# A change to a kernel

A Trainium2 kernel in raw Bass. Each change is traced through the code before it is run; then its result is given, and at the end why.

## The inputs

From the reference program:

~~~python
kernel_name = 'mk_seq_preln_d1_jaxref_r8_2ebc8a'
_drawn_inputs = setup_inputs
def setup_inputs(seed: int=0):
    np.random.seed(seed)
    _w = jnp.asarray
    def _L0_attn_setup():
        import jax, jax.numpy as jnp
        import numpy as np
        HIDDEN = 256
        N_HEADS = 16
        HEAD_DIM = HIDDEN // N_HEADS
        def rotate_half(x):
            x1, x2 = jnp.split(x, 2, axis=-1)
            return jnp.concatenate([-x2, x1], axis=-1)
        key = jax.random.key(seed)
        k0, k1, k2, k3, k4 = jax.random.split(key, 5)
        B, S = (1, 256)
        scale = 1.0 / np.sqrt(HIDDEN)
        return {'hidden_states': jax.random.normal(k0, (B, S, HIDDEN), dtype=jnp.float32), 'Wq': jax.random.normal(k1, (HIDDEN, HIDDEN), dtype=jnp.float32) * scale, 'Wk': jax.random.normal(k2, (HIDDEN, HIDDEN), dtype=jnp.float32) * scale, 'Wv': jax.random.normal(k3, (HIDDEN, HIDDEN), dtype=jnp.float32) * scale, 'Wo': jax.random.normal(k4, (HIDDEN, HIDDEN), dtype=jnp.float32) * scale, 'gate': jnp.zeros((1, N_HEADS, 1, 1), dtype=jnp.float32)}
    _L0_attn_in = _L0_attn_setup()
    def _L0_ffn_setup():
        import jax, jax.numpy as jnp
        import numpy as np
        B, S, D, H = (4, 256, 256, 1024)
        def fwht(x):
            orig_shape = x.shape
            n = orig_shape[-1]
            x = x.reshape(-1, n)
            h = 1
            while h < n:
                xb = x.reshape(-1, n // (2 * h), 2, h)
                a = xb[:, :, 0, :]
                b = xb[:, :, 1, :]
                x = jnp.stack([a + b, a - b], axis=2).reshape(-1, n)
                h *= 2
            scale = jnp.asarray(1.0 / np.sqrt(n), dtype=x.dtype)
            return (x * scale).reshape(orig_shape)
        key = jax.random.key(seed)
        kx, k1, k2, k3 = jax.random.split(key, 4)
        x = jax.random.normal(kx, (B, S, D), dtype=jnp.float32)
        W1 = jax.random.normal(k1, (H, D), dtype=jnp.float32) * (1.0 / np.sqrt(D))
        W2 = jax.random.normal(k2, (D, H), dtype=jnp.float32) * (1.0 / np.sqrt(H))
        W3 = jax.random.normal(k3, (H, D), dtype=jnp.float32) * (1.0 / np.sqrt(D))
        return {'x': x, 'W1': W1, 'W2': W2, 'W3': W3}
    _L0_ffn_in = _L0_ffn_setup()
    _d = {'L0_attn_hidden_states': _L0_attn_in['hidden_states'], 'L0_attn_Wq': _L0_attn_in['Wq'], 'L0_attn_Wk': _L0_attn_in['Wk'], 'L0_attn_Wv': _L0_attn_in['Wv'], 'L0_attn_Wo': _L0_attn_in['Wo'], 'L0_attn_gate': _L0_attn_in['gate'], 'L0_ffn_W1': _L0_ffn_in['W1'], 'L0_ffn_W2': _L0_ffn_in['W2'], 'L0_ffn_W3': _L0_ffn_in['W3']}
    _x0 = _d['L0_attn_hidden_states']
    _d['L0_attn_hidden_states'] = jax.random.normal(jax.random.fold_in(jax.random.key(seed), 1), (4, 256, 256), dtype=_x0.dtype)
    del _x0
    return _d
def setup_inputs(seed=0):
    import zlib
    import numpy as np
    out = dict(_drawn_inputs(seed))
    spreads = {'L0_attn_gate': (0.0, 2.0)}
    factors = {}
    for name, (base, spread) in spreads.items():
        noise = np.random.default_rng([zlib.crc32(name.encode()), seed]).standard_normal(out[name].shape)
        drawn = base * np.exp(spread * noise) if base else spread * noise
        out[name] = jnp.asarray(drawn.astype(out[name].dtype))
    for name, factor in factors.items():
        out[name] = (out[name] * factor).astype(out[name].dtype)
    return out
~~~

## The kernel

This version passes the check below. Parts that the changes do not touch are left out, as marked.

~~~python
from contextlib import ExitStack
import numpy as np
import concourse.bass as bass
from concourse import mybir
F32 = mybir.dt.float32
F32R = mybir.dt.float32r
ALU = mybir.AluOpType
ACT = mybir.ActivationFunctionType
AX = mybir.AxisListType
P = 128
NB, S, D = 4, 256, 256
NH, HD = 16, 16
FF = 1024
TT = S // P
DC = D // P
FC = FF // P
NG = NH // 4
HH = NH // DC
STRIP = 32
VW = HD + 1
MAXROW = 64
EPS = 1e-5
SCALE = HD ** -0.5
C_ID, C_HAD, C_COS, C_SIN, C_MASK = 0, P, 2 * P, 2 * P + S, 2 * P + 2 * S
NCONST = C_MASK + HH
def shape_constants():
# ... lines 27 to 32 left out
    inv_freq = inv_freq.reshape(HH, HD).T.reshape(P)
    angle = inv_freq[:, None] * np.arange(S, dtype=np.float32)[None, :]
    c = np.zeros((P, NCONST), np.float32)
    c[:, C_ID:C_ID + P] = np.eye(P)
    c[:, C_HAD:C_HAD + P] = 1 - 2 * parity
    c[:, C_COS:C_COS + S] = np.cos(angle)
# ... lines 39 to 44 stand in the diff
            return ctx.enter_context(nc.sbuf_tensor(name, shape, dt))
        def sem(name):
# ... lines 47 to 56 stand in the diff
        xs = sb("xs", [P, NB, TT, D])
        cst = sb("cst", [P, NCONST])
        ident = cst[:, C_ID:C_ID + P]
        had = cst[:, C_HAD:C_HAD + P]
        cos2 = cst[:, C_COS:C_COS + S].unsqueeze(1).broadcast_to([P, 2, S])
        sin2 = cst[:, C_SIN:C_SIN + S].unsqueeze(1).broadcast_to([P, 2, S])
        mask = cst[:, C_MASK:C_MASK + HH].unsqueeze(2).broadcast_to([P, HH, VW])
        wide_raw = sb("wide_raw", [P, 2, DC, FF])
        narrow_raw = sb("narrow_raw", [P, 2048])
# ... lines 66 to 73 stand in the diff
        w13_hi = sb("w13_hi", [P, 2, DC, FF], F32R)
# ... lines 75 to 81 stand in the diff
        rstd = sb("rstd", [P, TT])
        mhalf = sb("mhalf", [P, TT])
        xn = sb("xn", [P, TT, D])
        hT_hi = sb("hT_hi", [P, DC, S], F32R)
        hT_lo = sb("hT_lo", [P, DC, S], F32R)
        h2T_hi = sb("h2T_hi", [P, DC, S], F32R)
# ... lines 88 to 90 left out
        roped = sb("roped", [P, DC, 2, S])
        part_hi = sb("part_hi", [P, DC, 2, S], F32R)
        part_lo = sb("part_lo", [P, DC, 2, S], F32R)
        feat = sb("feat", [P, DC, 2, S])
        q_stack = sb("q_stack", [P, NH, S], F32R)
# ... lines 96 to 134 stand in the diff
        ROUNDS = range(-1, NB + 1)
        def chunk(b, c):
# ... lines 137 to 146 stand in the diff
            if has(r - 1):
                LN_ORDER.append((2, r - 1))
            if has(r + 2):
                LN_ORDER.append((1, r + 2))
        LN = {key: n for n, key in enumerate(LN_ORDER)}
        def xn_read(n):
            which, b = LN_ORDER[n]
            return (hT_ps if which == 1 else h2T_ps), b + 1
        def butterfly(engine, s):
# ... lines 156 to 160 left out
            src, dst = ((w2_raw, w2_b), (w2_b, w2_raw), (w2_raw, w2_b))[s]
# ... lines 162 to 165 left out
        def _(sp):
# ... lines 167 to 169 left out
            for m, w in enumerate((wqT, wkT)):
                sp.dma_start(wqkv_raw[:, m], w.rearrange("(c p) n -> p c n", p=P)).then_inc(wqkv_in[m], 16)
            sp.dma_start(xs[:, 1], xv(x, 1)).then_inc(x_in[1], 16)
            for m, w in enumerate((w1T, w3T)):
                sp.dma_start(wide_raw[:, m], w.rearrange("(c p) n -> p c n", p=P)).then_inc(w13_in[m], 16)
            sp.wait_ge(wqkv_hi_s, 3)
            sp.wait_ge(wqkv_lo_s, 3)
# ... lines 177 to 191 stand in the diff
                    for m, s in slots:
                        sp.dma_start((q_stack, k_stack)[m][HD * s:HD * s + HD, HH * c:HH * c + HH, :].bitcast(F32),
                                     src[:, c, m, :].bitcast(F32)).then_inc(stack_in[c], 16)
            def load_max(b):
                sp.wait_ge(nm_lo_s, b + 1)
                sp.dma_start(q_stack[MAXROW + 1:MAXROW + 2, :, :].rearrange("o h (t n) -> o (h t) n", t=TT).bitcast(F32),
# ... lines 198 to 213 left out
        def _(act):
# ... lines 215 to 219 left out
            for m in range(3):
                act.wait_ge(wqkv_in[m], 16)
                act.activation(wqkv_hi[:, m], wqkv_raw[:, m], ACT.Copy).then_inc(wqkv_hi_s, 1)
            def evac_hT(b):
# ... lines 224 to 226 left out
                act.activation(hT_hi[:], misc_bank[0][:], ACT.Copy).then_inc(hT_hi_s, 1)
# ... lines 228 to 234 stand in the diff
                if b < 2:
                    act.wait_ge(v_const, 4)
                else:
                    act.wait_ge(pv_group, NG * (b - 1))
                act.activation(v_strips[b % 2][:, :, :, 0:HD],
                               v_bank[b][:].rearrange("p t (h e) -> p t h e", e=HD), ACT.Copy).then_inc(v_sb, 1)
# ... lines 241 to 243 left out
            def evac_kfT(b):
                act.wait_ge(kfT_ps, b + 1)
# ... lines 246 to 258 stand in the diff
                    act.wait_ge(maxrow_in, 32 * b)
                act.activation(nmT_hi[:], pv_bank[0:TT * NH, 0, 0:P], ACT.Copy, scale=-1.0).then_inc(nm_hi_s, 1)
                act.wait_ge(nm_hi_s, b + 1)
                act.dma_start(q_stack[MAXROW:MAXROW + 1, :, :].rearrange("o h (t n) -> o (h t) n", t=TT).bitcast(F32),
                              nmT_hi[:].bitcast(F32)).then_inc(maxrow_in, 16)
            def exp_head(b, h):
                act.wait_ge(exp_ps, NH * b + h + 1)
                if NH * b + h >= 8:
# ... lines 267 to 281 stand in the diff
                    act.wait_ge(up_ps, FC * b)
                act.activation(h2T_hi[:], pv_bank[:], ACT.Copy).then_inc(h2T_hi_s, 1)
# ... lines 284 to 304 left out
            def evac_hadamard(u):
                act.wait_ge(had_ps, u + 1)
                act.activation(w2_raw[:, 2 * u:2 * u + 2, :], exp_bank[u % 2][:], ACT.Copy, scale=1.0 / 64).then_inc(had_sb, 1)
            def split_w2():
                act.wait_ge(fly, 6)
                act.activation(w2_hi[:], w2_b, ACT.Copy).then_inc(w2_hi_s, 1)
            evac_hT(0)
            for m in range(2):
# ... lines 313 to 319 stand in the diff
                    split_parts(r + 1, 0)
                if r == 0:
                    evac_hadamard(2)
                    evac_hadamard(3)
                if has(r - 2):
# ... lines 325 to 333 left out
                if r < 0:
# ... lines 335 to 337 left out
                    evac_kfT(0)
# ... lines 339 to 341 left out
                ffn_step(chunk(r - 1, 1))
# ... lines 343 to 351 stand in the diff
                        exp_head(r, h)
                    if h in (2, 6, 12):
                        ffn_step(chunk(r - 1, {2: 4, 6: 5, 12: 6}[h]))
                    if h == 5 and has(r + 1):
# ... lines 356 to 373 stand in the diff
        @block.gpsimd
        def _(pool):
            pool.memset(mhalf[:], -0.5).then_inc(mhalf_set, 1)
            pool.memset(q_stack[:].bitcast(F32), 0.0).then_inc(stack_zero, 1)
# ... lines 378 to 384 left out
            def rope_sums(b, c):
                pool.wait_ge(feat_s, b)
                pool.wait_ge(part_hi_s, DC * b)
                pool.wait_ge(part_lo_s, DC * b)
                pool.wait_ge(rope_prod, 4 * b + 2 * c + 2)
                pool.tensor_tensor(roped[:, c], prod[:, 2 * c], prod[:, 2 * c + 1],
                                   (ALU.subtract, ALU.add)[c]).then_inc(rope_sum, 1)
# ... lines 392 to 398 stand in the diff
                pool.tensor_scalar(elu, roped[:], 0.0, None, ALU.min).then_inc(neg_s, 1)
            def hid_low(n):
# ... lines 401 to 403 left out
                if n >= 3:
# ... lines 405 to 421 stand in the diff
            for r in range(0, NB + 1):
                if has(r + 1):
                    rope_sums(r + 1, 0)
                if has(r - 1):
                    ln_power(LN[(2, r - 1)])
# ... lines 427 to 437 left out
                for c in range(2, FC if r == NB else FC - 1):
# ... lines 439 to 446 stand in the diff
        @block.vector
        def _(dve):
# ... lines 449 to 455 stand in the diff
            def ln_statistics(n):
                which, b = LN_ORDER[n]
                if which == 1:
# ... lines 459 to 465 stand in the diff
                    dve.bn_stats(stats[:, tt, :], src[:, tt, :]).then_inc(ln_stats, 1)
                if n >= 1:
                    dve.wait_ge(ln_xn, TT * n)
                for tt in range(TT):
                    dve.wait_ge(ln_stats, TT * n + tt + 1)
# ... lines 471 to 475 left out
            def ln_normalise(n):
                which, b = LN_ORDER[n]
# ... lines 478 to 491 left out
            def row_maxima(b, heads):
                for h in heads:
                    n = NH * b + h
                    dve.wait_ge(score_ps, n + 1)
                    if h == 0 and b >= 1:
                        dve.wait_ge(maxT_ps, b)
                    dve.tensor_reduce(rowmax[:, h, :], score_bank[h % 2][:], AX.X, ALU.max).then_inc(rowmax_s, 1)
# ... lines 499 to 514 left out
            def first_negative_part():
                dve.wait_ge(rope_sum, DC)
                dve.tensor_scalar(elu, roped[:], 0.0, None, ALU.min).then_inc(neg_s, 1)
# ... lines 518 to 583 stand in the diff
                    dve.wait_ge(maxrow_in, 32 * b)
                dve.scalar_tensor_tensor(out=nmT_lo[:], in0=pv_bank[0:TT * NH, 0, 0:P], scalar=-1.0,
                                         in1=nmT_hi[:].bitcast(F32), op0=ALU.mult, op1=ALU.subtract).then_inc(nm_lo_s, 1)
# ... lines 587 to 629 left out
            row_maxima(0, (0, 1))
            memory_strips(0)
            for r in range(0, NB + 1):
# ... lines 633 to 647 stand in the diff
                    if h == 12:
                        ffn_gate(chunk(r - 1, 0))
                if has(r):
# ... lines 651 to 656 stand in the diff
                    ln_statistics(LN[(1, r + 2)])
# ... lines 658 to 660 left out
                if has(r + 2):
                    ln_normalise(LN[(1, r + 2)])
# ... lines 663 to 670 stand in the diff
                if has(r + 2):
                    low_hT(r + 2)
                ffn_gate(chunk(r - 1, 6))
# ... lines 674 to 685 stand in the diff
        def _(pe):
            free = {}
            def claim(bank):
                if bank.name in free:
                    pe.wait_ge(*free[bank.name])
                return bank
# ... lines 692 to 695 left out
            def transpose_rows(n):
                which, b = LN_ORDER[n]
# ... lines 698 to 702 left out
                for c in range(DC):
                    for tt in range(TT):
                        mm = pe.transpose(bank[:, c, tt * P:tt * P + P], xn[:, tt, c * P:c * P + P], ident)
                mm.then_inc(done, 1)
                free[bank.name] = (reader, b + 1)
            def project_qk(b, part):
# ... lines 709 to 716 left out
                cols = slice(c * P, c * P + P)
                for k in range(DC):
                    mm = three(bank[:, m, :], (wqkv_hi[:, m, k, cols], wqkv_lo[:, m, k, cols]),
# ... lines 720 to 723 left out
            def project_v(b, tt):
# ... lines 725 to 729 left out
                for k in range(DC):
                    mm = three(bank[:, tt, :], (hT_hi[:, k, rows], hT_lo[:, k, rows]),
                               (wqkv_hi[:, 2, k, :], wqkv_lo[:, 2, k, :]), k == 0, k == DC - 1)
                if tt == TT - 1:
                    mm.then_inc(v_ps, 1)
                free[bank.name] = (v_sb, b + 1)
# ... lines 736 to 752 stand in the diff
                    pe.wait_ge(maxrow_in, 32 * (b + 1))
                bank = claim(exp_bank[h % 2])
                for tt in range(TT):
                    mm = pe.matmul(bank[:, tt, :], k_stack[:, h, tt * P:tt * P + P], q_stack[:, h, :],
# ... lines 757 to 777 stand in the diff
                for tt in range(TT):
                    for c in range(DC):
                        mm = pe.transpose(bank[:, tt, c * P:c * P + P], feat[:, c, 1, tt * P:tt * P + P], ident)
                mm.then_inc(kfT_ps, 1)
                free[bank.name] = (kfT_sb, b + 1)
            def memory(b):
                pe.wait_ge(kfT_sb, b + 1)
                pe.wait_ge(v_sb, b + 1)
                bank = claim(misc_bank[0])
                for c in range(DC):
                    for tt in range(TT):
                        mm = pe.matmul(bank[:, c, 0:HH * VW], kfT[:, tt, c * P:c * P + P],
# ... lines 790 to 818 stand in the diff
                    return
                b, c = divmod(n, FC)
                if m == 0 and c == 0:
                    if b == 0:
                        pe.wait_ge(w13_hi_s, 2)
# ... lines 824 to 827 left out
                cols = slice(c * P, c * P + P)
# ... lines 829 to 833 left out
                for k in range(DC):
                    mm = pe.matmul(bank[:, m, :], w13_hi[:, m, k, cols], h2T_lo[:, k, :], start=False, stop=(k == DC - 1))
# ... lines 836 to 838 left out
            def ffn_down(n):
# ... lines 840 to 852 left out
                for tt in range(TT):
                    mm = pe.matmul(bank[:, tt, :], hid_lo[:, n % 3, tt * P:tt * P + P], w2_hi[:, c, :],
# ... lines 855 to 857 left out
            def hadamard(u):
# ... lines 859 to 861 left out
                for k in range(2):
                    mm = pe.matmul(bank[:, k, :], had, w2_raw[:, 2 * u + k, :], start=True, stop=True)
# ... lines 864 to 879 left out
            for r in range(0, NB + 1):
                for h in range(NH):
                    if has(r) and h >= 2:
                        scores(r, (h,))
                    if h < 4 and has(r + 1):
# ... lines 885 to 894 stand in the diff
                        transpose_rows(LN[(2, r - 1)])
# ... lines 896 to 899 left out
                    for i in UP_AT[h]:
# ... lines 901 to 908 stand in the diff
                ffn_down(chunk(r - 1, 1))
                for h in range(NH):
                    if has(r):
                        shifted_scores(r, h)
# ... lines 913 to 920 stand in the diff
                        ffn_down(chunk(r - 1, DOWN_IN_EXP[h]))
                if r == NB:
                    for m in range(2):
                        ffn_up(chunk(r - 1, 7), m)
# ... lines 925 to 937 stand in the diff
           L0_ffn_W1, L0_ffn_W2, L0_ffn_W3):
    import concourse.bacc as bacc
    from concourse.bass_utils import run_bass_kernel_spmd
    def turned(w):
# ... lines 942 to 948 stand in the diff
        "gate": gates,
# ... lines 950 to 958 left out
~~~

## The check

Each version is built for the chip and then run in the instruction-level simulator with its race detector on. The run must end, and the outputs must be finite and agree with the reference within bounds. A version can fail by a data race, a semaphore race, a deadlock, NaN or inf, wrong values, a read of memory that it has not written, or a refusal by the build. The simulator fills memory that was never written with NaN and refuses most reads of bytes that still belong to an earlier tile.

## Change 1, to the kernel above

~~~diff
--- before.py
+++ after.py
@@ -39,6 +39,11 @@
     c[:, C_SIN:C_SIN + S] = np.sin(angle)
     c[:, C_MASK:C_MASK + HH] = (i[:, None] % HH == np.arange(HH)[None, :])
     return c
+class Bank:
+    def __init__(self, name, ap):
+        self.name, self.ap = name, ap
+    def __getitem__(self, index):
+        return self.ap[index]
 def build(nc, x, wqT, wkT, wvT, woT, gate, w1T, w3T, w2T, const, out):
     with ExitStack() as ctx:
         def sb(name, shape, dt=F32):
@@ -47,10 +52,13 @@
             return ctx.enter_context(nc.semaphore(name))
         def bank(name):
             return ctx.enter_context(nc.psum_tensor(name, [P, 2, 256], F32))
+        def bank_pair(name):
+            return ctx.enter_context(nc.psum_tensor(name, [P, 2, 2, 256], F32))
         score_bank = [bank("score_bank0"), bank("score_bank1")]
         exp_bank = [bank("exp_bank0"), bank("exp_bank1")]
         pv_bank = bank("pv_bank")
-        misc_bank = [bank("misc_bank0"), bank("misc_bank1")]
+        misc_pair = bank_pair("misc_pair")
+        misc_bank = [Bank("misc_bank0", misc_pair[:, 0]), Bank("misc_bank1", misc_pair[:, 1])]
         qk_bank = misc_bank[::-1]
         down_bank = bank("down_bank")
         v_bank = (down_bank,) + (misc_bank[0],) * (NB - 1)
@@ -66,8 +74,6 @@
         wqkv_raw = narrow_raw[:, 0:3 * DC * D].rearrange("p (m c n) -> p m c n", m=3, c=DC)
         w2_raw = narrow_raw[:, :].rearrange("p (c n) -> p c n", c=FC)
         w2_b = wide_raw[:, 1, :, :].rearrange("p c (k n) -> p (c k) n", n=D)
-        den_cols = narrow_raw[:, 0:NG * S]
-        rden = narrow_raw[:, NG * S:]
         ffn_work = [wide_raw[:, 0, 0, 256 * k:256 * k + 256] for k in range(3)]
         wqkv_hi = sb("wqkv_hi", [P, 3, DC, D], F32R)
         wqkv_lo = sb("wqkv_lo", [P, 3, DC, D], F32R)
@@ -75,7 +81,7 @@
         w13_lo = sb("w13_lo", [P, 2, DC, FF], F32R)
         w2_hi = sb("w2_hi", [P, FC, D], F32R)
         w2_lo = sb("w2_lo", [P, FC, D], F32R)
-        wo = sb("wo", [P, NG, D])
+        wo = sb("wo", [P, DC, D])
         stats = sb("stats", [P, TT, 6])
         mv = sb("mv", [P, TT, 2])
         var_eps = sb("var_eps", [P, TT])
@@ -96,39 +102,45 @@
         k_stack = sb("k_stack", [P, NH, S], F32R)
         v_strips = [sb("v_strips0", [P, TT, NH, STRIP]), sb("v_strips1", [P, TT, NH, STRIP])]
         kfT = sb("kfT", [P, TT, D])
-        mem = sb("mem", [P, DC, HH, STRIP])
-        rowmax = sb("rowmax", [P, NH, TT])
+        mem = sb("mem", [P, DC, HH, VW])
+        rowmax_pad = sb("rowmax_pad", [P, P])
+        rowmax = rowmax_pad[:, 0:NH * TT].rearrange("p (h t) -> p h t", t=TT)
         nmT_hi = sb("nmT_hi", [TT * NH, P], F32R)
         nmT_lo = sb("nmT_lo", [TT * NH, P], F32R)
         prob = sb("prob", [P, 8, TT, S])
         att = sb("att", [P, NG, S])
-        lin = wide_raw[:, 0, 1, :].rearrange("p (g n) -> p g n", g=NG)
-        inv = sb("inv", [P, NG, S // STRIP])
-        ginv = sb("ginv", [P, NG, S // STRIP])
-        gcol = sb("gcol", [P, NG])
-        gexp = sb("gexp", [P, NG])
-        gsum = sb("gsum", [P, NG])
-        gate2 = sb("gate2", [P, 2, NG])
+        att_n = sb("att_n", [P, TT, P])
+        lin_n = wide_raw[:, 0, 1, 0:TT * D].rearrange("p (t n) -> p t n", t=TT)
+        comb = wide_raw[:, 0, 1, TT * D:2 * TT * D].rearrange("p (t n) -> p t n", t=TT)
+        combT = sb("combT", [P, DC, S])
+        lin_inv = sb("lin_inv", [P, TT, NH])
+        lin_wt = sb("lin_wt", [P, TT, NH])
+        att_inv = sb("att_inv", [P, TT, HH])
+        att_wt = sb("att_wt", [P, TT, HH])
+        gcol = sb("gcol", [P, NH])
+        gexp = sb("gexp", [P, NH])
+        gsum = sb("gsum", [P, NH])
+        gate2 = sb("gate2", [P, 2, NH])
         hid_hi = sb("hid_hi", [P, 3, S], F32R)
         hid_lo = sb("hid_lo", [P, 3, S], F32R)
         x_in = [sem(f"x_in{b}") for b in range(NB)]
         wqkv_in = [sem(f"w{m}_in") for m in "qkv"]
         w13_in = [sem("w1_in"), sem("w3_in")]
-        (const_in, w2_in, wo_in, gate_in, mhalf_set, wo_zero, stack_zero, k_zero, v_const, mem_zero, wqkv_hi_s, wqkv_lo_s, w13_hi_s, w1_lo_s, w3_lo_s,
+        (const_in, w2_in, wo_in, gate_in, pad_zero, mhalf_set, stack_zero, k_zero, v_const, wqkv_hi_s, wqkv_lo_s, w13_hi_s, w1_lo_s, w3_lo_s,
          had_ps, had_sb, fly, w2_hi_s, w2_lo_s, gate_exp, gate_s) = [sem(n) for n in (
-             "const_in w2_in wo_in gate_in mhalf_set wo_zero stack_zero k_zero v_const mem_zero wqkv_hi_s wqkv_lo_s w13_hi_s w1_lo_s w3_lo_s "
+             "const_in w2_in wo_in gate_in pad_zero mhalf_set stack_zero k_zero v_const wqkv_hi_s wqkv_lo_s w13_hi_s w1_lo_s w3_lo_s "
              "had_ps had_sb fly w2_hi_s w2_lo_s gate_exp gate_s").split()]
         (ln_stats, ln_mv, ln_ve, ln_rstd, ln_xn, hT_ps, hT_hi_s, hT_lo_s, h2T_ps, h2T_hi_s, h2T_lo_s) = [
             sem(n) for n in ("ln_stats ln_mv ln_ve ln_rstd ln_xn hT_ps hT_hi_s hT_lo_s h2T_ps h2T_hi_s h2T_lo_s").split()]
         (qk_ps, v_ps, v_sb, rope_prod, rope_sum, part_hi_s, part_lo_s, neg_s, elu_s, feat_s, kfT_ps,
-         kfT_sb, mem_ps, mem_sb, lin_ps, lin_sb) = [sem(n) for n in (
+         kfT_sb, mem_ps, mem_sb, lin_ps) = [sem(n) for n in (
              "qk_ps v_ps v_sb rope_prod rope_sum part_hi_s part_lo_s neg_s elu_s feat_s kfT_ps "
-             "kfT_sb mem_ps mem_sb lin_ps lin_sb").split()]
+             "kfT_sb mem_ps mem_sb lin_ps").split()]
         stack_in = [sem("stack_in0"), sem("stack_in1")]
-        (score_ps, rowmax_s, maxT_ps, nm_hi_s, nm_lo_s, maxrow_in, exp_ps, prob_s, pv_group, att_sb, dencol_s,
-         inv_s, ginv_s, rden_s, norm_att, norm_lin, comb_s, wo_ps, x2_s) = [sem(n) for n in (
-             "score_ps rowmax_s maxT_ps nm_hi_s nm_lo_s maxrow_in exp_ps prob_s pv_group att_sb dencol_s "
-             "inv_s ginv_s rden_s norm_att norm_lin comb_s wo_ps x2_s").split()]
+        (score_ps, rowmax_s, maxT_ps, nm_hi_s, nm_lo_s, maxrow_in, exp_ps, prob_s, pv_group, att_sb, lin_inv_s, lin_wt_s, lin_n_s,
+         attT_ps, att_inv_s, att_wt_s, att_n_s, comb_s, combT_ps, combT_sb, wo_ps, x2_s) = [sem(n) for n in (
+             "score_ps rowmax_s maxT_ps nm_hi_s nm_lo_s maxrow_in exp_ps prob_s pv_group att_sb lin_inv_s lin_wt_s lin_n_s "
+             "attT_ps att_inv_s att_wt_s att_n_s comb_s combT_ps combT_sb wo_ps x2_s").split()]
         (up_ps, tanh_s, gated_s, hid_s, hid_hi_s, hid_lo_s, down_ps, y_s, y_out) = [sem(n) for n in (
             "up_ps tanh_s gated_s hid_s hid_hi_s hid_lo_s down_ps y_s y_out").split()]
         block = ctx.enter_context(nc.Block())
@@ -137,10 +149,12 @@
             return FC * b + c if 0 <= b < NB else None
         def chunk_bank(n):
             return (exp_bank if n % FC in (7, 0, 1, 2) else score_bank)[n % 2]
+        def stack_count(b):
+            return 16 * (6 + 7 * b)
         def has(b):
             return 0 <= b < NB
-        PIECES = (slice(0, 2), slice(2, 3), slice(3, 4))
-        NP = len(PIECES)
+        def lin_view():
+            return misc_pair[:].rearrange("p t c n -> p (t c) n")[:, :, 0:HH * VW].rearrange("p a (h e) -> p a h e", e=VW)
         LN_ORDER = []
         LN_ORDER.append((1, 0))
         for r in ROUNDS:
@@ -177,15 +191,14 @@
             sp.dma_start(w2_raw, w2T.rearrange("(c p) n -> p c n", p=P)).then_inc(w2_in, 16)
             for b in range(2, NB):
                 sp.dma_start(xs[:, b], xv(x, b)).then_inc(x_in[b], 16)
-            sp.wait_ge(wo_zero, 1)
-            for j in range(4):
-                sp.dma_start(wo[STRIP * j:STRIP * j + HD, :, :],
-                             woT.rearrange("(g j e) n -> j e g n", j=4, e=HD)[j]).then_inc(wo_in, 16)
+            sp.dma_start(wo[:], woT.rearrange("(c p) n -> p c n", p=P)).then_inc(wo_in, 16)
             def load_stacks(b, c):
                 if b == 0:
                     sp.wait_ge(stack_zero, 2)
                 else:
                     sp.wait_ge(exp_ps, NH * (b - 1) + HH * (c + 1))
+                    sp.dma_start(q_stack[MAXROW:MAXROW + 2, HH * c:HH * c + HH, :].bitcast(F32),
+                                 k_stack[MAXROW + 2:MAXROW + 4, HH * c:HH * c + HH, :].bitcast(F32)).then_inc(stack_in[c], 16)
                 for src, ready, slots in ((part_hi, part_hi_s, ((0, 0), (0, 2), (1, 0), (1, 1))),
                                           (part_lo, part_lo_s, ((0, 1), (1, 2)))):
                     sp.wait_ge(ready, DC * b + c + 1)
@@ -228,7 +241,7 @@
             def split_parts(b, c):
                 act.wait_ge(rope_sum, DC * b + c + 1)
                 if b >= 1:
-                    act.wait_ge(stack_in[c], 96 * b)
+                    act.wait_ge(stack_in[c], stack_count(b - 1))
                 act.activation(part_hi[:, c], roped[:, c], ACT.Copy).then_inc(part_hi_s, 1)
             def evac_v(b):
                 act.wait_ge(v_ps, b + 1)
@@ -246,13 +259,6 @@
                 if b >= 1:
                     act.wait_ge(mem_ps, b)
                 act.activation(kfT[:], misc_bank[0][:], ACT.Copy).then_inc(kfT_sb, 1)
-            def evac_lin(b, u):
-                act.wait_ge(lin_ps, 2 * b + u + 1)
-                if b == 0:
-                    act.wait_ge(w1_lo_s, 1)
-                else:
-                    act.wait_ge(comb_s, NP * b)
-                act.activation(lin[:, 2 * u:2 * u + 2, :], misc_bank[u][:], ACT.Copy).then_inc(lin_sb, 1)
             def split_max(b):
                 act.wait_ge(maxT_ps, b + 1)
                 if b >= 1:
@@ -267,15 +273,15 @@
                     act.wait_ge(pv_group, (NH * b + h - 8) // 4 + 1)
                 act.activation(prob[:, h % 8], exp_bank[h % 2][:], ACT.Exp, scale=SCALE).then_inc(prob_s, 1)
             def evac_att(b, u):
-                gs = PIECES[u]
-                act.wait_ge(pv_group, NG * b + gs.stop)
+                act.wait_ge(pv_group, NG * b + 2 * u + 2)
+                if b >= 1:
+                    act.wait_ge(attT_ps, 2 * (b - 1) + u + 1)
+                act.activation(att[:, 2 * u:2 * u + 2, :], pv_bank[:], ACT.Copy).then_inc(att_sb, 1)
+            def evac_combT(b, u):
+                act.wait_ge(combT_ps, 2 * b + u + 1)
                 if b >= 1:
                     act.wait_ge(wo_ps, b)
-                src = (pv_bank[:], pv_bank[:, 0:1], misc_bank[1][:, 0:1])[u]
-                act.activation(att[:, gs, :], src, ACT.Copy).then_inc(att_sb, 1)
-            def evac_x2(b):
-                act.wait_ge(ln_stats, TT * (LN[(2, b)] + 1))
-                act.activation(xs[:, b], pv_bank[:], ACT.Copy).then_inc(x2_s, 1)
+                act.activation(combT[:, u, :], pv_bank[:, 0, :], ACT.Copy).then_inc(combT_sb, 1)
             def evac_h2T(b):
                 act.wait_ge(h2T_ps, b + 1)
                 if b >= 1:
@@ -313,7 +319,7 @@
                 split_wide(m)
             for r in ROUNDS:
                 if has(r - 1):
-                    evac_x2(r - 1)
+                    evac_combT(r - 1, 1)
                 if r < 0:
                     evac_v(0)
                 if has(r + 1):
@@ -343,9 +349,6 @@
                 if has(r):
                     split_max(r)
                 ffn_step(chunk(r - 1, 2))
-                if has(r):
-                    evac_lin(r, 0)
-                    evac_lin(r, 1)
                 ffn_step(chunk(r - 1, 3))
                 for h in range(NH):
                     if has(r):
@@ -356,18 +359,18 @@
                         exp_elu(r + 1)
                     if h == 8 and has(r + 2):
                         evac_hT(r + 2)
-                    if h == 11 and has(r):
+                    if h == 10 and has(r):
                         evac_att(r, 0)
+                    if h == 14 and has(r):
+                        evac_combT(r, 0)
                     if h == 15 and has(r - 1):
                         if r == NB:
                             ffn_tanh(chunk(r - 1, 7))
                         split_hid(chunk(r - 1, 6))
+                if has(r + 1):
+                    evac_kfT(r + 1)
                 if has(r):
                     evac_att(r, 1)
-                if has(r + 1):
-                    evac_kfT(r + 1)
-                if has(r):
-                    evac_att(r, 2)
                 if r == 0:
                     split_w2()
             split_hid(chunk(NB - 1, 7))
@@ -392,7 +395,7 @@
             def low_parts(b):
                 for c in range(DC):
                     pool.wait_ge(part_hi_s, DC * b + c + 1)
-                    pool.wait_ge(stack_in[c], 96 * b)
+                    pool.wait_ge(stack_in[c], stack_count(b - 1))
                     pool.tensor_tensor(part_lo[:, c], roped[:, c], part_hi[:, c].bitcast(F32), ALU.subtract).then_inc(part_lo_s, 1)
             def negative_part(b):
                 pool.wait_ge(rope_sum, DC * (b + 1))
@@ -405,17 +408,12 @@
                     pool.wait_ge(down_ps, n - 2)
                 pool.tensor_tensor(hid_lo[:, n % 3, :], ffn_work[n % 3], hid_hi[:, n % 3, :].bitcast(F32),
                                    ALU.subtract).then_inc(hid_lo_s, 1)
-            def norm_linear(b):
-                pool.wait_ge(rden_s, (NP + 1) * b + 1)
-                v = lin.rearrange("p g n -> p (g n)")
-                pool.tensor_tensor(v, v, rden, ALU.mult).then_inc(norm_lin, 1)
             ln_power(0)
             pool.memset(k_stack[:].bitcast(F32), 0.0).then_inc(k_zero, 1)
             pool.wait_ge(k_zero, 1)
             pool.memset(k_stack[MAXROW:MAXROW + 2].bitcast(F32), 1.0).then_inc(stack_zero, 1)
             pool.wait_ge(stack_zero, 2)
             ln_power(1)
-            pool.memset(wo[:], 0.0).then_inc(wo_zero, 1)
             for m, done in enumerate((w1_lo_s, w3_lo_s)):
                 pool.wait_ge(w13_hi_s, m + 1)
                 pool.tensor_tensor(w13_lo[:, m], wide_raw[:, m], w13_hi[:, m].bitcast(F32), ALU.subtract).then_inc(done, 1)
@@ -439,8 +437,6 @@
                     hid_low(chunk(r - 1, c))
                     if c == 3 and has(r + 2):
                         ln_power(LN[(1, r + 2)])
-                    if c == 4 and has(r):
-                        norm_linear(r)
                 if r == 0:
                     pool.wait_ge(w2_hi_s, 1)
                     pool.tensor_tensor(w2_lo[:], w2_b, w2_hi[:].bitcast(F32), ALU.subtract).then_inc(w2_lo_s, 1)
@@ -449,7 +445,7 @@
             def zeros_and_ones():
                 for k in range(2):
                     dve.memset(v_strips[k][:], 0.0).then_inc(v_const, 1)
-                dve.memset(mem[:], 0.0).then_inc(mem_zero, 1)
+                dve.memset(rowmax_pad[:, NH * TT:], 0.0).then_inc(pad_zero, 1)
                 dve.wait_ge(v_const, 2)
                 for k in range(2):
                     dve.memset(v_strips[k][:, :, :, HD:VW], 1.0).then_inc(v_const, 1)
@@ -459,7 +455,9 @@
                     dve.wait_ge(x_in[b], 16)
                 else:
                     dve.wait_ge(wo_ps, b + 1)
-                src = xs[:, b] if which == 1 else pv_bank
+                    dve.tensor_tensor(xs[:, b], xs[:, b], pv_bank[:], ALU.add).then_inc(x2_s, 1)
+                    dve.wait_ge(x2_s, b + 1)
+                src = xs[:, b]
                 if n >= 1:
                     dve.wait_ge(ln_mv, TT * n)
                 for tt in range(TT):
@@ -518,66 +516,62 @@
             def features(b):
                 dve.wait_ge(elu_s, b + 1)
                 if b >= 1:
-                    dve.wait_ge(lin_ps, 2 * b)
+                    dve.wait_ge(lin_ps, b)
                 dve.scalar_tensor_tensor(out=feat[:].rearrange("p c m n -> p (c m n)"),
                                          in0=roped[:].rearrange("p c m n -> p (c m n)"), scalar=1.0,
                                          in1=elu.rearrange("p c m n -> p (c m n)"),
                                          op0=ALU.add, op1=ALU.max).then_inc(feat_s, 1)
             def memory_strips(b):
                 dve.wait_ge(mem_ps, b + 1)
-                if b == 0:
-                    dve.wait_ge(mem_zero, 1)
-                else:
-                    dve.wait_ge(lin_ps, 2 * b)
+                if b >= 1:
+                    dve.wait_ge(lin_ps, b)
                 for c in range(DC):
-                    dve.tensor_tensor(mem[:, c, :, 0:VW],
+                    dve.tensor_tensor(mem[:, c],
                                       misc_bank[0][:, c, 0:HH * VW].rearrange("p (h e) -> p h e", e=VW),
                                       mask, ALU.mult).then_inc(mem_sb, 1)
-            def weights(b, use):
-                n = (NP + 1) * b + use
-                groups = slice(0, NG) if use == 0 else PIECES[use - 1]
-                cols = slice(groups.start * S, groups.stop * S)
-                blocks = den_cols[:, cols].rearrange("p (k n) -> p k n", n=STRIP)
-                if use == 0:
-                    dve.wait_ge(lin_sb, 2 * (b + 1))
-                    src = lin
-                    if b == 0:
-                        dve.wait_ge(gate_s, 3)
-                        dve.wait_ge(fly, 6)
-                        dve.wait_ge(had_ps, 4)
-                    else:
-                        dve.wait_ge(ginv_s, n)
-                        dve.wait_ge(norm_att, NP * b)
+            def linear_part(b):
+                dve.wait_ge(lin_ps, b + 1)
+                if b == 0:
+                    dve.wait_ge(gate_s, 3)
+                    dve.wait_ge(w1_lo_s, 1)
                 else:
-                    dve.wait_ge(att_sb, NP * b + use)
-                    src = att[:, groups, :]
-                    dve.wait_ge(inv_s, n)
-                dve.transpose(den_cols[:, cols], src.rearrange("p g n -> p (g n)")).then_inc(dencol_s, 1)
-                dve.wait_ge(dencol_s, n + 1)
+                    dve.wait_ge(lin_wt_s, b)
+                src = lin_view()
+                dve.reciprocal(lin_inv[:].rearrange("p t (c h) -> p (t c) h", h=HH), src[:, :, :, HD]).then_inc(lin_inv_s, 1)
+                dve.wait_ge(lin_inv_s, b + 1)
+                if b >= 1:
+                    dve.wait_ge(lin_n_s, b)
+                dve.tensor_tensor(lin_wt[:], lin_inv[:], gate2[:, 1, :].unsqueeze(1).broadcast_to([P, TT, NH]), ALU.mult).then_inc(lin_wt_s, 1)
+                dve.wait_ge(lin_wt_s, b + 1)
+                if b >= 1:
+                    dve.wait_ge(comb_s, 2 * b)
+                dve.tensor_tensor(lin_n[:].rearrange("p t (c h e) -> p (t c) h e", h=HH, e=HD), src[:, :, :, 0:HD],
+                                  lin_wt[:].rearrange("p t (c h) -> p (t c) h", h=HH).unsqueeze(3).broadcast_to([P, TT * DC, HH, HD]),
+                                  ALU.mult).then_inc(lin_n_s, 1)
+            def combine(b, u):
+                n = 2 * b + u
+                strips = pv_bank[:].rearrange("p t (s e) -> p (t s) e", e=STRIP)
+                dve.wait_ge(attT_ps, n + 1)
                 if n >= 1:
-                    dve.wait_ge(ginv_s, n)
-                dve.reciprocal(inv[:, groups].rearrange("p g k -> p (g k)"), blocks[:, :, HD]).then_inc(inv_s, 1)
-                dve.wait_ge(inv_s, n + 1)
+                    dve.wait_ge(att_wt_s, n)
+                dve.reciprocal(att_inv[:].rearrange("p t h -> p (t h)"), strips[:, :, HD]).then_inc(att_inv_s, 1)
+                dve.wait_ge(att_inv_s, n + 1)
                 if n >= 1:
-                    dve.wait_ge(rden_s, n)
-                gw = gate2[:, 1 if use == 0 else 0, groups]
-                width = [P, groups.stop - groups.start, S // STRIP]
-                dve.tensor_tensor(ginv[:, groups], inv[:, groups], gw.unsqueeze(2).broadcast_to(width), ALU.mult).then_inc(ginv_s, 1)
-                dve.wait_ge(ginv_s, n + 1)
-                if use > 0:
-                    dve.wait_ge(norm_lin, b + 1)
-                full = [P, width[1] * width[2], STRIP]
-                dve.transpose(rden[:, cols].rearrange("p (k n) -> p k n", n=STRIP),
-                              ginv[:, groups].rearrange("p g k -> p (g k)").unsqueeze(2).broadcast_to(full)).then_inc(rden_s, 1)
-            def combine(b, u):
-                weights(b, u + 1)
-                dve.wait_ge(rden_s, (NP + 1) * b + u + 2)
-                gs = PIECES[u]
-                piece = att[:, gs, :].rearrange("p g n -> p (g n)")
-                dve.tensor_tensor(piece, piece, rden[:, gs.start * S:gs.stop * S], ALU.mult).then_inc(norm_att, 1)
-                dve.wait_ge(norm_att, NP * b + u + 1)
-                dve.wait_ge(norm_lin, b + 1)
-                dve.tensor_tensor(piece, piece, lin[:, gs, :].rearrange("p g n -> p (g n)"), ALU.add).then_inc(comb_s, 1)
+                    dve.wait_ge(att_n_s, n)
+                dve.tensor_tensor(att_wt[:], att_inv[:], gate2[:, 0, HH * u:HH * u + HH].unsqueeze(1).broadcast_to([P, TT, HH]),
+                                  ALU.mult).then_inc(att_wt_s, 1)
+                dve.wait_ge(att_wt_s, n + 1)
+                if n >= 1:
+                    dve.wait_ge(comb_s, n)
+                dve.tensor_tensor(att_n[:].rearrange("p t (h e) -> p (t h) e", e=HD), strips[:, :, 0:HD],
+                                  att_wt[:].rearrange("p t h -> p (t h)").unsqueeze(2).broadcast_to([P, TT * HH, HD]),
+                                  ALU.mult).then_inc(att_n_s, 1)
+                dve.wait_ge(att_n_s, n + 1)
+                dve.wait_ge(lin_n_s, b + 1)
+                if b >= 1:
+                    dve.wait_ge(combT_ps, n - 1)
+                cols = slice(u * P, u * P + P)
+                dve.tensor_tensor(comb[:, :, cols], att_n[:], lin_n[:, :, cols], ALU.add).then_inc(comb_s, 1)
             def low_max(b):
                 dve.wait_ge(nm_hi_s, b + 1)
                 if b >= 1:
@@ -633,15 +627,13 @@
                 for h in range(NH):
                     if has(r) and h >= 2:
                         row_maxima(r, (h,))
-                    if h == 2 and has(r - 1):
-                        combine(r - 1, 2)
                     if 3 <= h < 7 and has(r + 1):
                         rope_product(r + 1, h - 3)
                     if h == 4 and has(r - 1):
                         ln_statistics(LN[(2, r - 1)])
                     if h == 7:
                         ffn_gate(chunk(r - 2, 7))
-                    if h == 5 and has(r - 1):
+                    if h == 6 and has(r - 1):
                         ln_normalise(LN[(2, r - 1)])
                     if h == 9 and has(r - 1):
                         low_h2T(r - 1)
@@ -651,6 +643,8 @@
                     low_max(r)
                 ffn_gate(chunk(r - 1, 1))
                 ffn_gate(chunk(r - 1, 2))
+                if has(r):
+                    linear_part(r)
                 if has(r - 2):
                     second_residual(r - 2)
                 if has(r + 2):
@@ -663,8 +657,6 @@
                 if r == 0:
                     butterfly(dve, 2)
                 ffn_gate(chunk(r - 1, 4))
-                if has(r):
-                    weights(r, 0)
                 if has(r + 1):
                     features(r + 1)
                 ffn_gate(chunk(r - 1, 5))
@@ -674,12 +666,10 @@
                 if has(r):
                     combine(r, 0)
                 if has(r + 1):
-                    row_maxima(r + 1, (0,))
+                    row_maxima(r + 1, (0, 1))
+                    memory_strips(r + 1)
                 if has(r):
                     combine(r, 1)
-                if has(r + 1):
-                    row_maxima(r + 1, (1,))
-                    memory_strips(r + 1)
             ffn_gate(chunk(NB - 1, 7))
             second_residual(NB - 1)
         @block.tensor
@@ -736,17 +726,19 @@
             def scores(b, heads):
                 for h in heads:
                     if h % HH == 0:
-                        pe.wait_ge(stack_in[h // HH], 96 * (b + 1))
+                        pe.wait_ge(stack_in[h // HH], stack_count(b))
                     bank = claim(score_bank[h % 2])
                     for tt in range(TT):
-                        mm = pe.matmul(bank[:, tt, :], q_stack[0:MAXROW, h, tt * P:tt * P + P], k_stack[0:MAXROW, h, :],
+                        mm = pe.matmul(bank[:, tt, :], q_stack[:, h, tt * P:tt * P + P], k_stack[:, h, :],
                                        start=True, stop=True)
                     mm.then_inc(score_ps, 1)
                     free[bank.name] = (rowmax_s, NH * b + h + 1)
             def transpose_max(b):
                 pe.wait_ge(rowmax_s, NH * (b + 1))
+                if b == 0:
+                    pe.wait_ge(pad_zero, 1)
                 bank = claim(pv_bank)
-                pe.transpose(bank[0:TT * NH, 0, 0:P], rowmax[:].rearrange("p h t -> p (h t)"), ident).then_inc(maxT_ps, 1)
+                pe.transpose(bank[:, 0, 0:P], rowmax_pad[:], ident).then_inc(maxT_ps, 1)
                 free[bank.name] = (nm_lo_s, b + 1)
             def shifted_scores(b, h):
                 if h == 0:
@@ -757,21 +749,33 @@
                                    start=True, stop=True)
                 mm.then_inc(exp_ps, 1)
                 free[bank.name] = (prob_s, NH * b + h + 1)
-            def product_v(b, g, tt):
-                if g == 0 and tt == 0:
+            def product_v(b, g):
+                if g == 0:
                     pe.wait_ge(v_sb, b + 1)
-                bank, half = (pv_bank, g % 2) if g < 3 else (misc_bank[1], 0)
-                if tt == 0:
-                    pe.wait_ge(prob_s, NH * b + 4 * g + 4)
-                    if g != 1:
-                        claim(bank)
-                for j in range(4):
-                    h = 4 * g + j
-                    mm = pe.matmul(bank[STRIP * j:STRIP * j + STRIP, half, :], v_strips[b % 2][:, tt, h, :],
-                                   prob[:, h % 8, tt, :], start=(tt == 0), stop=(tt == TT - 1))
-                if tt == TT - 1:
-                    mm.then_inc(pv_group, 1)
-                free[bank.name] = (att_sb, NP * b + (1, 1, 2, 3)[g])
+                pe.wait_ge(prob_s, NH * b + 4 * g + 4)
+                bank = claim(pv_bank) if g % 2 == 0 else pv_bank
+                for tt in range(TT):
+                    for j in range(4):
+                        h = 4 * g + j
+                        mm = pe.matmul(bank[STRIP * j:STRIP * j + STRIP, g % 2, :], v_strips[b % 2][:, tt, h, :],
+                                       prob[:, h % 8, tt, :], start=(tt == 0), stop=(tt == TT - 1))
+                mm.then_inc(pv_group, 1)
+                free[bank.name] = (att_sb, 2 * b + g // 2 + 1)
+            def transpose_att(b, u):
+                pe.wait_ge(att_sb, 2 * b + u + 1)
+                bank = claim(pv_bank)
+                for tt in range(TT):
+                    for g in range(2):
+                        mm = pe.transpose(bank[:, tt, g * P:g * P + P], att[:, 2 * u + g, tt * P:tt * P + P], ident)
+                mm.then_inc(attT_ps, 1)
+                free[bank.name] = (att_n_s, 2 * b + u + 1)
+            def transpose_comb(b, u):
+                pe.wait_ge(comb_s, 2 * b + u + 1)
+                bank = claim(pv_bank)
+                for tt in range(TT):
+                    mm = pe.transpose(bank[:, 0, tt * P:tt * P + P], comb[:, tt, u * P:u * P + P], ident)
+                mm.then_inc(combT_ps, 1)
+                free[bank.name] = (combT_sb, 2 * b + u + 1)
             def transpose_features(b):
                 pe.wait_ge(feat_s, b + 1)
                 bank = claim(misc_bank[0])
@@ -790,29 +794,26 @@
                                        v_strips[b % 2][:, tt, HH * c:HH * c + HH, 0:VW],
                                        start=(tt == 0), stop=(tt == TT - 1))
                 mm.then_inc(mem_ps, 1)
-                free[bank.name] = (mem_sb, 2 * (b + 1))
-            def read_memory(b, c):
-                pe.wait_ge(mem_sb, 2 * (b + 1))
-                bank = claim(misc_bank[c])
-                for u in range(2):
-                    mm = pe.matmul(bank[:, u, :], mem[:, c, 4 * u:4 * u + 4, :].rearrange("p h e -> p (h e)"),
-                                   feat[:, c, 0, :], start=True, stop=True)
+                free[bank.name] = (mem_sb, DC * (b + 1))
+            def read_memory(b):
+                pe.wait_ge(mem_sb, DC * (b + 1))
+                for tt in range(TT):
+                    bank = claim(misc_bank[tt])
+                    for c in range(DC):
+                        mm = pe.matmul(bank[:, c, 0:HH * VW], feat[:, c, 0, tt * P:tt * P + P],
+                                       mem[:, c].rearrange("p h e -> p (h e)"), start=True, stop=True)
+                    free[bank.name] = (lin_n_s, b + 1)
                 mm.then_inc(lin_ps, 1)
-                free[bank.name] = (lin_sb, 2 * b + c + 1)
-            def residual_in(b):
+            def project_out(b):
+                if b == 0:
+                    pe.wait_ge(wo_in, 16)
+                pe.wait_ge(combT_sb, 2 * (b + 1))
                 bank = claim(pv_bank)
                 for tt in range(TT):
-                    pe.matmul(bank[:, tt, :], ident, xs[:, b, tt, :], start=(tt == 0), stop=False, skip_group_check=True)
-            def project_out(b, g):
-                if g == 0 and b == 0:
-                    pe.wait_ge(wo_in, 64)
-                pe.wait_ge(comb_s, NP * b + (1, 1, 2, 3)[g])
-                bank = pv_bank
-                for tt in range(TT):
-                    mm = pe.matmul(bank[:, tt, :], att[:, g, tt * P:tt * P + P], wo[:, g, :],
-                                   start=False, stop=(g == NG - 1), skip_group_check=True)
-                if g == NG - 1:
-                    mm.then_inc(wo_ps, 1)
+                    for c in range(DC):
+                        mm = pe.matmul(bank[:, tt, :], combT[:, c, tt * P:tt * P + P], wo[:, c, :],
+                                       start=(c == 0), stop=(c == DC - 1))
+                mm.then_inc(wo_ps, 1)
                 free[bank.name] = (x2_s, b + 1)
             def ffn_up(n, m):
                 if n is None:
@@ -885,10 +886,10 @@
                         project_qk(r + 1, h)
                     if h in (6, 7) and r == 0:
                         hadamard(h - 4)
-                    if h == 0 and has(r - 1):
-                        residual_in(r - 1)
-                    if 1 <= h < 5 and has(r - 1):
-                        project_out(r - 1, h - 1)
+                    if h == 1 and has(r - 1):
+                        transpose_comb(r - 1, 1)
+                    if h == 3 and has(r - 1):
+                        project_out(r - 1)
                     if h in (9, 10) and has(r + 1):
                         project_v(r + 1, h - 9)
                     if h == 8 and has(r - 1):
@@ -901,8 +902,7 @@
                         ffn_up(chunk(r - 1, i // 2), i % 2)
                 if has(r):
                     transpose_max(r)
-                    read_memory(r, 0)
-                    read_memory(r, 1)
+                    read_memory(r)
                 for m in range(2):
                     ffn_up(chunk(r - 1, 3), m)
                 ffn_down(chunk(r - 1, 0))
@@ -913,8 +913,12 @@
                     if h in UP_IN_EXP:
                         c, m = UP_IN_EXP[h]
                         ffn_up(chunk(r - 1, c), m)
-                    if has(r) and h >= 5 and h % 4 in (1, 2):
-                        product_v(r, h // 4 - 1, h % 4 - 1)
+                    if has(r) and h in (5, 9):
+                        product_v(r, h // 4 - 1)
+                    if has(r) and h == 11:
+                        transpose_att(r, 0)
+                    if has(r) and h == 14:
+                        transpose_comb(r, 0)
                     if h == 7 and has(r + 2):
                         transpose_rows(LN[(1, r + 2)])
                     if h in DOWN_IN_EXP:
@@ -925,13 +929,14 @@
                 if has(r + 1):
                     transpose_features(r + 1)
                 ffn_down(chunk(r - 1, 5))
+                if has(r):
+                    product_v(r, 2)
+                    product_v(r, 3)
                 if has(r + 1):
                     scores(r + 1, (0, 1))
+                    memory(r + 1)
                 if has(r):
-                    for tt in range(TT):
-                        product_v(r, NG - 1, tt)
-                if has(r + 1):
-                    memory(r + 1)
+                    transpose_att(r, 1)
                 ffn_down(chunk(r - 1, 6))
             ffn_down(chunk(NB - 1, 7))
 def kernel(L0_attn_hidden_states, L0_attn_Wq, L0_attn_Wk, L0_attn_Wv, L0_attn_Wo, L0_attn_gate,
@@ -942,7 +947,7 @@
         return np.ascontiguousarray(np.asarray(w).T)
     def by_dim(w):
         return np.ascontiguousarray(np.asarray(w).T.reshape(D, DC, HH, HD).transpose(0, 1, 3, 2).reshape(D, D))
-    gates = np.ascontiguousarray(np.repeat(np.asarray(L0_attn_gate).reshape(NG, 4).T, STRIP, axis=0))
+    gates = np.ascontiguousarray(np.broadcast_to(np.asarray(L0_attn_gate).reshape(1, NH), (P, NH)))
     arrays = {
         "x": np.ascontiguousarray(L0_attn_hidden_states),
         "wqT": by_dim(L0_attn_Wq), "wkT": by_dim(L0_attn_Wk), "wvT": turned(L0_attn_Wv), "woT": turned(L0_attn_Wo),
~~~

### Trace

1. The diff in order.
- `Bank` wraps a name and an AP. `misc_pair` is one PSUM tensor `[P,2,2,256]` with two `Bank` views.
- `den_cols` and `rden` go. `wo` shrinks to `[P,DC,D]`, `mem` is packed to VW, and `rowmax` becomes a view of `rowmax_pad`.
- `lin_n` and `comb` lie in `wide_raw[:,0,1]`. New tiles are `att_n`, `combT`, `lin_*` and `att_*`; the gate tiles are widened to NH.
- Semaphores: `pad_zero`, `lin_*`, `attT_ps`, `combT_*` and others come; `mem_zero`, `wo_zero`, `lin_sb` and others go. `stack_count(b)` replaces 96*(b+1).
- SP: one `wo` DMA, and a zeroing DMA into q rows 64:66. `scores` contracts over all 128 rows.
- ACT: `evac_lin` and `evac_x2` go, `evac_att` has two pieces, `evac_combT` is new. Pool loses `norm_linear`.
- DVE: `linear_part`, a new `combine`, and the residual add in `ln_statistics`.
- PE: `product_v`, `transpose_att`, `transpose_comb`, `read_memory` and `project_out` change.

2. PSUM. Score 2, exp 2, pv 1, pair 2 and down 1 make 8 banks of 2 KiB. All sizes are multiples of a bank, so `misc_pair[:, t]` is one bank. `claim` uses `bank.name`, which `Bank` carries. `lin_view` reads two banks in one DVE instruction; the Trainium skill, Advanced Engine Details and Errata, says trn2 allows several banks in one instruction. Each operation has only one PSUM tensor input.

3. SBUF in bytes. xs 8192, cst 3104, wide 16384, narrow 8192, wqkv 12288, w13 32768, w2 16384, wo 2048, LN small tiles 88, xn 2048, three hT tiles 6144, roped 4096, part 8192, feat 4096, stacks 32768, v 8192, kfT 2048, mem 1088, rowmax_pad 512, nmT 1024, prob 16384, att 4096, att_n 1024, combT 2048, weights 384, gates 320 and hid 6144 sum to 200056. Omitted lines 88 to 90 must supply `h2T_lo` (2048) and `prod` (8192 by its indices), giving 210296. The limit is about 208 KiB. Growth is 816 bytes, and a separate 4096-byte `elu` would already have overflowed the old version. It fits with about 2.5 KiB left.

4. Do stale max rows enter `scores`? For b=0 q rows 64 and 65 are memset to zero. For b=1 the SP DMA copies `k_stack[66:68]`, which is zero since only 64:66 become 1.0 and the slots end at row 48. It is issued after `exp_ps >= 8(c+1)`, so the earlier readers are done. PE passed `maxrow_in` before those matmuls, so the earlier max-row DMAs landed too. Counts: 6 DMAs make 96, then 7 more make 208 = `stack_count(1)`; at b=3 it is 432. Max rows of b are written only after `maxT_ps`, which follows every `scores(b)` in PE order. Rows 68:128 are zero.

5. Can the early zeroing DMA meet somebody's `stack_in` wait? `split_parts(1)` and `low_parts(1)` wait for 96. The zeroing DMA starts only after exp heads of b=0, hence after PE saw 96. So 96 is always reached by the six old DMAs. `low_parts(0)` would wait for -16, but Pool's printed prologue has no such call and its loop starts at batch 1.

6. `transpose_max` now reads all 128 columns. Columns 32:128 are zeroed by DVE under `pad_zero`, awaited for b=0; columns 0:32 under `rowmax_s`. ACT still reads only output rows 0:32.

7. Linear path. `mem[:, c]` is written whole through the mask, so dropping `mem_zero` leaves no unwritten byte; reuse waits `lin_ps >= b`. `read_memory` gives tokens by 8x17. DVE takes column 16 as denominator and scales by `gate2[:,1]`. The `wide_raw` bytes are guarded by `w1_lo_s >= 1`, beyond `ffn_work`'s half. Both banks are freed by `lin_n_s` b+1, the last of both PSUM reads; `lin_ps` on the last matmul covers both, because matmuls complete in order. For b>=1 `comb_s >= 2b` protects `lin_n`.

8. Attention path. Strip s of transposed u is g*4+j, so the head is 8u+s, and `comb` column u*128+16s+e matches `woT`'s `(c p)` rows. pv_bank chain for b=0: max → `nm_lo_s` 1; groups 0 and 1 → `att_sb` 1; transpose → `att_n_s` 1; comb → `combT_sb` 1; groups 2 and 3 → `att_sb` 2; transpose → `att_n_s` 2; comb → `combT_sb` 2; project → `x2_s` 1. Every user claims, except odd groups, which follow their even group with no reader yet. Group 0 finishes both tt before group 1's start flag, so clearing the bank's bits loses nothing.

9. Reuse: `att` waits `attT_ps`, `combT` waits `wo_ps >= b`, and `comb` waits `combT_ps >= n-1`; for n=7 that is 6, the u=1 transpose of b=2.

10. Does PE block at h=14? `transpose_comb(r,0)` needs DVE past `ffn_gate(chunk 6)`. ACT does `ffn_step(6)` after head 12, before head 13. The old PE needed head 13's exp for score 15, so up for chunk 6 lies at h<=14, and `UP_IN_EXP` stands before this call. `split_hid(5)`, if in that step, needs down of chunk 2; `DOWN_IN_EXP` is left out, and only an entry 2 as late as 15 would close a cycle. The exp loop holds only chunks 2 to 4, so nothing printed shows that. ACT's `evac_combT(r,0)` follows head 14, whose score precedes the call.

11. Tail: PE issues groups 2 and 3, scores(r+1), memory, `transpose_att(r,1)`. ACT does `evac_kfT` before `evac_att(r,1)`; DVE does row maxima, strips, `combine(r,1)`. The orders agree. Next round ACT starts with `evac_combT(r,1)`, PE transposes at h=1 and projects at h=3, and DVE consumes at h=4 after score 4, issued later on PE without needing DVE's residual.

12. Residual: DVE adds PSUM into `xs[:, b]`, then waits `x2_s` before `bn_stats`. The earlier `ln_xn` wait covers the LN1 reads. `ln_normalise`'s source is left out; nothing printed shows it reading pv_bank.

13. Nothing is found on any printed line. The riskiest new access is `scores` reading q rows 64:66, closed by `stack_count(b)` counting the zeroing DMA. The unseen `DOWN_IN_EXP` and `ln_normalise` lines leave some doubt. The forecast is a pass.

Verdict before the run: it passes the check (chance of passing: 85 in 100).

### Result

The version passed the check. It also gave the right result on a Trainium2 chip.

## Why change 1 passed

A near version deadlocked:

~~~text
DeadlockException: Deadlock detected!
simulate(): machine quiescent with 6 timeline(s) still parked — deadlock:
  Core 0: PE waits for SP, SP waits for DVE, DVE waits for PE.
  Core 0: PE is stuck at I-1904 (EventSemaphore, just before kernel.py:728): stack_in0 (Sem156) is 192 and must be >= 208. SP I-106 (DMACopy, kernel.py:202) would add 16, but comes 2 instructions after I-103, where SP is stuck; 11 more instructions would add to it.
  Core 0: SP is stuck at I-103 (DMACopy, kernel.py:206): nm_lo_s (Sem162) is 1 and must be >= 2. DVE I-1180 (TensorScalarPtr, kernel.py:575) would add 1, but comes 52 instructions after I-1089, where DVE is stuck; 2 more instructions would add to it.
[cut]
~~~

From that version to this one (the hunks that bear on the fault; 3 others are left out):

~~~diff
--- before.py
+++ after.py
@@ -150,4 +150,6 @@
         def chunk_bank(n):
             return (exp_bank if n % FC in (7, 0, 1, 2) else score_bank)[n % 2]
+        def stack_count(b):
+            return 16 * (6 + 7 * b)
         def has(b):
             return 0 <= b < NB
@@ -196,4 +198,6 @@
                 else:
                     sp.wait_ge(exp_ps, NH * (b - 1) + HH * (c + 1))
+                    sp.dma_start(q_stack[MAXROW:MAXROW + 2, HH * c:HH * c + HH, :].bitcast(F32),
+                                 k_stack[MAXROW + 2:MAXROW + 4, HH * c:HH * c + HH, :].bitcast(F32)).then_inc(stack_in[c], 16)
                 for src, ready, slots in ((part_hi, part_hi_s, ((0, 0), (0, 2), (1, 0), (1, 1))),
                                           (part_lo, part_lo_s, ((0, 1), (1, 2)))):
@@ -723,5 +727,5 @@
                 for h in heads:
                     if h % HH == 0:
-                        pe.wait_ge(stack_in[h // HH], 112 * b + 96)
+                        pe.wait_ge(stack_in[h // HH], stack_count(b))
                     bank = claim(score_bank[h % 2])
                     for tt in range(TT):
~~~

The place where it could most easily have broken is the count on `stack_in`. `scores` waits for `stack_count(b)` = 16*(6+7*b), which is 208 for b=1, so SP must add seven increments in each batch after the first. Two DMAs from `part_lo` and four from `part_hi` give 96. The seventh is `sp.dma_start(q_stack[MAXROW:MAXROW + 2, ...], k_stack[MAXROW + 2:MAXROW + 4, ...])`, and it makes 96+112 = 208.

The near version already waited for `112 * b + 96` but had no such DMA. Its count for b=1 ended at 96+96 = 192, as the message says: `stack_in0` "is 192 and must be >= 208". The next increment, I-106, stands behind SP's wait on `nm_lo_s`, which needs DVE, which needs PE. The rule that decides the case comes from the code: a waited total must be reached by increments that do not stand behind the waiter itself.

The DMA also carries data. `scores` contracts over all 128 rows and `k_stack` rows 64 and 65 are 1.0, so without it the previous batch's max rows would be added to the scores.

The order of `evac_combT(r - 1, 1)` before `split_parts(r + 1, 0)` on ACT likely matters too: the other order would close a cycle through `split_parts(r + 1, 0)`, `row_maxima` at h=4 and `project_out` at h=3. No run shown here tests this.

The trace in hindsight. Step 4 decided it: it counted 96, then seven more DMAs to 208 and 432 for b=3, and step 5 showed that the early DMA cannot fill the wait for 96. The byte sum in step 3 recounts to 200056, and the growth to 816.

Step 11 recorded that "ACT starts with `evac_combT(r,1)`" without asking what the other order would do.

Step 3 leaned on left-out lines for `h2T_lo` and `prod`, step 10 on `DOWN_IN_EXP`, step 12 on `ln_normalise`, and step 5 on Pool's left-out loop calls. The pass settles those doubts for the simulator, and the right chip result agrees.

To carry over. When a change raises a semaphore target per batch, count the increments that the issuing queue makes before each wait, for the first and second batch, and check that the next increment does not stand behind the waiter itself.
